# A change to a kernel

A Trainium2 kernel in raw Bass. Each change is traced through the code before it is run; then its result is given, and at the end why.

## The inputs

From the reference program:

~~~python
kernel_name = 'mk_conv_attn_hybrid_d2_conv_nchw128_r2_78ef41'
_drawn_inputs = setup_inputs
def setup_inputs(seed: int=0):
    np.random.seed(seed)
    _w = jnp.asarray
    def _rec_inputs():
        import jax
        import jax.numpy as jnp
        _gk = jax.random.key(seed)
        x = -0.0005207 + 1.001 * jax.random.normal(jax.random.fold_in(_gk, 1), (4, 64, 32, 32), jnp.float32)
        return x
    x = _rec_inputs()
    def _L0_conv_setup():
        import jax, jax.numpy as jnp
        import numpy as np
        B, C, H, W = (4, 64, 32, 32)
        MEDIA_C = 32
        key = jax.random.key(seed)
        ks = jax.random.split(key, 5)
        return {'x': jax.random.normal(ks[0], (B, C, H, W), dtype=jnp.float32), 'wq': jax.random.normal(ks[1], (MEDIA_C, C), dtype=jnp.float32) * (1.0 / np.sqrt(C)), 'wk': jax.random.normal(ks[2], (MEDIA_C, C), dtype=jnp.float32) * (1.0 / np.sqrt(C)), 'wv': jax.random.normal(ks[3], (MEDIA_C, C), dtype=jnp.float32) * (1.0 / np.sqrt(C)), 'wo': jax.random.normal(ks[4], (C, MEDIA_C), dtype=jnp.float32) * (1.0 / np.sqrt(MEDIA_C))}
    _L0_conv_all = _L0_conv_setup()
    _L0_conv_in = {k: v for k, v in _L0_conv_all.items() if k in ('wq', 'wk', 'wv', 'wo')}
    del _L0_conv_all
    def _L1_attn_setup():
        import jax, jax.numpy as jnp
        import numpy as np
        key = jax.random.key(seed)
        inputs = jax.random.normal(key, (4, 2048, 64), dtype=jnp.float32)
        return {'inputs': inputs}
    _L1_attn_all = _L1_attn_setup()
    _L1_attn_in = {k: v for k, v in _L1_attn_all.items() if k in ()}
    del _L1_attn_all
    def _L1_ffn_setup():
        import jax, jax.numpy as jnp
        import numpy as np
        B, N, D, C, E, K = (8, 4096, 64, 64, 8, 2)
        key = jax.random.key(seed)
        k0, k1, k2 = jax.random.split(key, 3)
        x = jax.random.normal(k0, (B, N, D), dtype=jnp.float32)
        router_w = jax.random.normal(k1, (D, E), dtype=jnp.float32) * 0.05
        router_b = jnp.zeros((E,), dtype=jnp.float32)
        expert_w = jax.random.normal(k2, (E, D, C), dtype=jnp.float32) * (1.0 / np.sqrt(D))
        expert_b = jnp.zeros((E, C), dtype=jnp.float32)
        return {'x': x, 'router_w': router_w, 'router_b': router_b, 'expert_w': expert_w, 'expert_b': expert_b}
    _L1_ffn_all = _L1_ffn_setup()
    _L1_ffn_in = {k: v for k, v in _L1_ffn_all.items() if k in ('router_w', 'router_b', 'expert_w', 'expert_b')}
    del _L1_ffn_all
    return {'x': x, 'L0_conv_wq': _L0_conv_in['wq'], 'L0_conv_wk': _L0_conv_in['wk'], 'L0_conv_wv': _L0_conv_in['wv'], 'L0_conv_wo': _L0_conv_in['wo'], 'L1_ffn_router_w': _L1_ffn_in['router_w'], 'L1_ffn_router_b': _L1_ffn_in['router_b'], 'L1_ffn_expert_w': _L1_ffn_in['expert_w'], 'L1_ffn_expert_b': _L1_ffn_in['expert_b']}
def setup_inputs(seed=0):
    import zlib
    import numpy as np
    out = dict(_drawn_inputs(seed))
    spreads = {'L1_ffn_router_b': (0.0, 0.1), 'L1_ffn_expert_b': (0.0, 0.274)}
    factors = {}
    for name, (base, spread) in spreads.items():
        noise = np.random.default_rng([zlib.crc32(name.encode()), seed]).standard_normal(out[name].shape)
        drawn = base * np.exp(spread * noise) if base else spread * noise
        out[name] = jnp.asarray(drawn.astype(out[name].dtype))
    for name, factor in factors.items():
        out[name] = (out[name] * factor).astype(out[name].dtype)
    return out
~~~

## The kernel

This version passes the check below. Parts that the changes do not touch are left out, as marked.

~~~python
from contextlib import ExitStack
import concourse.bass as bass
from concourse import mybir
ALU = mybir.AluOpType
ACT = mybir.ActivationFunctionType
AX = mybir.AxisListType
F32 = mybir.dt.float32
F32R = mybir.dt.float32r
F16 = mybir.dt.float16
P = 128
B, C, N, M, E = 4, 64, 1024, 32, 8
CHUNK = 512
T = N // P
EPS = 1e-5
ONE = M
ROW = 3 * M
# ... lines 17 to 22 stand in the diff
BODY = []
LAST = []
for j in range(T):
    BODY += [f"s{j}"] + [f"mx{i}" for i in MX_AT[j]] + {6: ["yT-"], 7: ["mrow"]}.get(j, [])
# ... lines 27 to 37 stand in the diff
    return ([n for n, b in uses if b == buf] or [None])[-1]
def col(tile):
    return (tile % 2) * CHUNK + (tile // 2) * P
def build(nc, x, wq, wk, wv, wo, rw, rb, ew, eb, out):
    ctx = ExitStack()
    with ctx:
        def sb(name, shape, dt=F32):
            return ctx.enter_context(nc.sbuf_tensor(name, shape, dt))
        def sem(name):
            return ctx.enter_context(nc.semaphore(name))
        ident = sb("ident", [P, P])
# ... lines 49 to 61 left out
        e1 = sb("e1", [P, E * C], F32R)
        e2 = sb("e2", [P, E * C], F32R)
# ... lines 64 to 67 left out
        eb_blk = sb("eb_blk", [T * E, T, C])
# ... lines 69 to 72 left out
        kst = sb("kst", [P, N], F32R)
# ... lines 74 to 95 left out
        tok2 = sb("tok2", [P, T, C])
        odiv = sb("odiv", [P, T, C])
        stats2 = sb("stats2", [P, T, 6])
        sm2 = sb("sm2", [P, 7, T])
        cen2 = sb("cen2", [P, T, C])
        wdup = sb("wdup", [P, T, 2, C])
        wst = sb("wst", [P, N], F32R)
# ... lines 103 to 106 left out
        cand2 = sb("cand2", [P, T, E])
        landing = sb("landing", [P, 1])
        pick1 = sb("pick1", [P, T, E])
        pick2 = sb("pick2", [P, T, E])
# ... lines 111 to 119 stand in the diff
        y = sb("y", [P, T, C])
        ob = sb("ob", [P, CHUNK])
        ring = ctx.enter_context(nc.psum_tensor("ring", [P, RING, 2, CHUNK], F32))
        acc1 = ctx.enter_context(nc.psum_tensor("acc1", [P, CHUNK], F32))
        acc2 = ctx.enter_context(nc.psum_tensor("acc2", [P, CHUNK], F32))
        s_fill = sem("ring_filled")
# ... lines 126 to 131 left out
        s_x = [sem(f"x_loaded{b}") for b in range(B)]
# ... lines 133 to 147 left out
        s_mrow = sem("maxrow_ready")
# ... lines 149 to 168 left out
        s_oT = sem("att2_read")
        s_t2 = sem("rinv2_ready")
        s_tk2 = sem("tok2_ready")
        s_ln2 = sem("ln2_step")
# ... lines 173 to 178 stand in the diff
        s_lg1 = sem("logits_first_part")
        s_lg = sem("logits_ready")
        s_top = sem("top2_step")
        s_gap = sem("logit_gap_ready")
        s_eg = sem("gap_exp_ready")
        s_gate = sem("gates_ready")
        s_gT = sem("gates_turned")
        s_gt = sem("gates_transposed")
        s_gb = sem("expert_bias_summed")
        s_gbs = sem("ybias_ready")
# ... lines 189 to 195 stand in the diff
        s_ob_free = sem("ob_free")
# ... lines 197 to 203 stand in the diff
        RELEASE.update({f"e{g}": (s_prod, T // 2, T // 2 + g + 1) for g in range(T // 2)})
        NEXT = {"q+", "k+", "vx+", "mrow", "po"} | {f"mx{i}" for i in range(T)} | {f"st{j}" for j in range(T)}
        def release(name, part, i):
            s, per, at = RELEASE[name]
            image = i + (part == "body" and name in NEXT) - (name == "yT-")
            return s, image * per + at
        def place(part, name, i):
            uses = {"first": FIRST, "body": BODY, "last": LAST}[part]
            idx = use(uses, name)
            k = uses[idx][1]
            before = last_use(uses[:idx], k)
            if part == "first":
                return k, idx, (before, "first", 0) if before else None
            if part == "body":
                before = (before, "body", i) if before else (last_use(BODY, k), "body", i - 1)
                return k, len(FIRST) + i * len(BODY) + idx, before
            before = (before, "last", B - 1) if before else (last_use(BODY, k), "body", B - 2)
            return k, len(FIRST) + (B - 1) * len(BODY) + idx, before
        class Steps:
            def __init__(self, engine, s, per_image, b):
                self.engine, self.s, self.per, self.base, self.n = engine, s, per_image, b * per_image, 0
            def then(self, instruction):
                self.n += 1
                instruction.then_inc(self.s, 1)
                self.engine.wait_ge(self.s, self.base + self.n)
            def end(self):
                assert self.n == self.per, (self.n, self.per)
        block = ctx.enter_context(nc.Block())
        @block.sync
        def _(sp):
# ... lines 234 to 243 left out
            for h in range(2):
                sp.dma_start(e_in[h * C:(h + 1) * C, :, :], ew.rearrange("e d c -> d e c")).then_inc(s_ew, 16)
                sp.dma_start(r_in[h * C:(h + 1) * C, :], rw).then_inc(s_ew, 16)
            sp.dma_start(rb_all[:, :], rb.rearrange("(a e) -> a e", a=1).to_broadcast([P, E])).then_inc(s_ew, 16)
            for t in range(T):
                sp.dma_start(eb_in[t * E:(t + 1) * E, :], eb).then_inc(s_ew, 16)
            for b in range(2, B):
                load_x(b)
            def store(b, image):
                sp.wait_ge(s_ob, b + 2)
                for h in range(2):
                    sp.dma_start(image[:, h * CHUNK:(h + 1) * CHUNK], ob[h * C:(h + 1) * C, :]).then_inc(s_out, 16)
                sp.wait_ge(s_out, 2 * 16 * (b + 1))
                sp.sem_inc(s_ob_free, 1)
            flat = out.rearrange("b c h w -> (b c) (h w)")
# ... lines 259 to 265 stand in the diff
            pool.memset(ident[:, :], 0.0).then_inc(s_pool, 1)
            pool.wait_ge(s_pool, 1)
            pool.affine_select(out=ident[:, :], in_=ident[:, :], compare_op=ALU.not_equal, fill=1.0, base=0,
# ... lines 269 to 273 left out
            pool.memset(minus_half[:, :], -0.5).then_inc(s_half, T // 2)
            pool.memset(y[:, :, :], 0.0).then_inc(s_y, 1)
            pool.memset(gate[:, T:2 * T, :], 0.0).then_inc(s_gbs, 1)
            pool.memset(xin[:, B, :], 0.0).then_inc(s_prod, T // 2)
            for e in range(E):
                last = pool.memset(ramp[:, :, e:e + 1], float(E - e))
# ... lines 280 to 286 left out
            def rstd(b, s_ve, s_rs, sm):
                pool.wait_ge(s_ve, b + 1)
                pool.tensor_tensor(sm[:, 3, :], sm[:, 2, :], minus_half[:, :], ALU.pow).then_inc(s_rs, 1)
            def split_x(b, slot):
                pool.wait_ge(s_xr, b + 1)
                first = xst[C:P, :]
                pool.tensor_tensor(first, slot, first.bitcast(F32), ALU.subtract).then_inc(s_xs, 1)
                pool.wait_ge(s_xs, b + 1)
            def split_qk(b):
                pool.wait_ge(s_qf, b)
                first = qst[M:2 * M, :]
                pool.tensor_tensor(first, qk_f[M:2 * M, :], first.bitcast(F32), ALU.subtract).then_inc(s_qks, 1)
                pool.wait_ge(s_qks, 2 * b + 1)
                pool.wait_ge(s_kf, b)
                first = kst[2 * M:3 * M, :]
                pool.tensor_tensor(first, qk_f[2 * M:3 * M, :], first.bitcast(F32), ALU.subtract).then_inc(s_qks, 1)
                pool.wait_ge(s_qks, 2 * b + 2)
# ... lines 304 to 317 stand in the diff
            pool.wait_ge(s_rs1, 1)
            split_qk(1)
            with pool.Fori(0, B - 1) as i:
                pool.wait_ge(s_y, i + 1)
                split_x(i + 2, xin[C:P, bass.ds(i + 2, 1), :].rearrange("p a n -> p (a n)"))
                rstd(i, s_ve2, s_rs2, sm2)
                rstd(i + 1, s_ve1, s_rs1, sm1)
                tree = Steps(pool, s_tree, 2 * (T // 2) + 1, i)
                sum_pair(i, 0, tree)
# ... lines 327 to 339 stand in the diff
                k, _, before = place(part, name, i)
                if before:
                    pe.wait_ge(*release(*before))
                return ring[:, k]
            def flat(buf):
                return buf.rearrange("p a n -> p (a n)")
            def project_qk(part, i, b, which, name):
# ... lines 347 to 349 left out
                for h in range(2):
                    rows = xst[:, h * CHUNK:(h + 1) * CHUNK]
                    pe.matmul(buf[0:ROW, h, :], w1[:, which].rearrange("p r m -> p (r m)"), rows, start=True, stop=False)
                    mm = pe.matmul(buf[0:ROW, h, :], w2[:, which].rearrange("p r m -> p (r m)"), rows, start=False, stop=True)
                mm.then_inc(s_fill, 1)
            def project_v(part, i, name):
                buf = take(part, name, i)
                for tile in range(T):
# ... lines 358 to 360 left out
                    mm = pe.matmul(buf[:, tile // 4, o:o + M + C], toks, vx2[:, :], start=False, stop=True)
                mm.then_inc(s_fill, 1)
            def max_scores(part, i, b, tile):
# ... lines 364 to 366 left out
                for h in range(2):
                    mm = pe.matmul(buf[:, h, :], kst[0:ROW, col(tile):col(tile) + P], qst[0:ROW, h * CHUNK:(h + 1) * CHUNK],
                                   start=True, stop=True)
                mm.then_inc(s_fill, 1)
            def max_row(part, i, b):
                buf = take(part, "mrow", i)
                pe.wait_ge(s_nm, 2 * (b + 1))
                for tile in range(T):
                    c = col(tile)
                    mm = pe.matmul(flat(buf)[0:ROW + 2, c:c + P], nmax[:, tile, :], ident_r[:, :], start=True, stop=True)
# ... lines 377 to 385 stand in the diff
            def weigh(acc, stationary, prob, j, s_p, s_sum, b):
                pe.wait_ge(s_p, T * b + j + 1)
                for h in range(2):
                    mm = pe.matmul(acc[h * C:(h + 1) * C, :], stationary[:, j, :], prob[:, j % 2, h * CHUNK:(h + 1) * CHUNK],
                                   start=(j == 0), stop=(j == T - 1))
                if j == T - 1:
                    mm.then_inc(s_sum, 1)
            def project_out(part, i, b):
                buf = take(part, "po", i)
                pe.wait_ge(s_agg, b + 1)
                for t in range(4):
                    o = (t % 2) * 2 * (C + 1)
                    mm = pe.matmul(buf[:, t // 2, o:o + 2 * (C + 1)], agg[:, t * P:(t + 1) * P],
                                   wo_blk[:, :, :].rearrange("p h c -> p (h c)"), start=True, stop=True)
                mm.then_inc(s_fill, 1)
            def u_transposed(b):
# ... lines 402 to 404 left out
                for which, bank in enumerate((acc1, acc2)):
                    for tile in range(T):
                        c = col(tile)
                        mm = pe.transpose(bank[:, :].bitcast(F16)[:, c:c + P],
                                          uhl[:, tile, which:which + 2, :].rearrange("p a c -> p (a c)"), ident_h[:, :])
                    mm.then_inc(s_uT, 1)
            def scores2(part, i, b, j):
# ... lines 412 to 415 left out
                for h in range(2):
                    pe.matmul(buf[:, h, :], z, zst[:, h * CHUNK:(h + 1) * CHUNK], start=True, stop=False)
                    mm = pe.matmul(buf[:, h, :], z, zsw[:, h * CHUNK:(h + 1) * CHUNK], start=False, stop=True)
                mm.then_inc(s_fill, 1)
            y_flat = y[:, :, :].rearrange("p t c -> p (t c)")
            def back_transposed(part, i, name, src, s_src, value):
                buf = take(part, name, i)
                pe.wait_ge(s_src, value)
                for t in range(4):
                    mm = pe.transpose(buf[:, 0, t * P:(t + 1) * P], src[:, t * P:(t + 1) * P], ident[:, :])
                mm.then_inc(s_fill, 1)
            def att2_transposed(b):
                pe.wait_ge(s_att2, b + 1)
# ... lines 429 to 444 stand in the diff
                                   start=True, stop=True)
                mm.then_inc(s_fill, 1)
            def experts(part, i, b, g):
                buf = take(part, f"e{g}", i)
                for h in range(2):
                    toks = wst[:, col(2 * g + h):col(2 * g + h) + P]
                    pe.matmul(buf[:, h, :], toks, e1[:, :], start=True, stop=False)
                    mm = pe.matmul(buf[:, h, :], toks, e2[:, :], start=False, stop=True)
                mm.then_inc(s_fill, 1)
            def gates_transposed(b):
                pe.wait_ge(s_oT, b + 1)
                pe.wait_ge(s_gate, b + 1)
                pe.transpose(acc2[:, 0:P], gate[:, :, :].rearrange("p t e -> p (t e)"), ident[:, :]).then_inc(s_gT, 1)
            def expert_bias(b):
                pe.wait_ge(s_gt, b + 1)
                pe.matmul(acc2[:, :], gate_t[:, :], eb_blk[:, :, :].rearrange("p t c -> p (t c)"),
                          start=True, stop=True).then_inc(s_gb, 1)
# ... lines 462 to 473 left out
                max_scores("first", 0, 0, tile)
# ... lines 475 to 489 left out
            with pe.Fori(0, B - 1) as i:
                for j in range(T):
                    scores2("body", i, i, j)
                    for tile in MX_AT[j]:
                        max_scores("body", i, i + 1, tile)
                    if j == 7:
                        max_row("body", i, i + 1)
                    if j:
                        weigh(acc2, u, prob2, j - 1, s_p2, s_av2, i)
                    if j == 6:
                        back_transposed("body", i, "yT-", y_flat, s_y, i + 1)
                scores1("body", i, i + 1, 0)
                weigh(acc2, u, prob2, T - 1, s_p2, s_av2, i)
                for j in range(1, T):
# ... lines 504 to 526 stand in the diff
                if j:
                    weigh(acc2, u, prob2, j - 1, s_p2, s_av2, b)
                if j == 6:
# ... lines 530 to 545 stand in the diff
                k, n, _ = place(part, name, i)
                act.wait_ge(s_fill, n + 1)
                return ring[:, k]
            def flat(buf):
                return buf.rearrange("p a n -> p (a n)")
            def round_x(slot):
                act.activation(xst[:, :], slot, ACT.Copy).then_inc(s_xr, 1)
            def round_q(part, i, name):
                act.activation(qst[0:ROW, :], flat(filled(part, name, i))[0:ROW, :], ACT.Copy).then_inc(s_qr, 1)
            def round_k(part, i, name):
                act.activation(kst[0:ROW, :], flat(filled(part, name, i))[0:ROW, :], ACT.Copy).then_inc(s_kr, 1)
            def keep_whole(part, i, name, rows, s):
                buf = filled(part, name, i)
                act.activation(qk_f[rows, :], flat(buf)[rows, :], ACT.Copy).then_inc(s, 1)
            def values(part, i, b, name):
                buf = filled(part, name, i)
                b4 = buf[:, :, 0:4 * (M + C)].rearrange("p a (t c) -> p a t c", c=M + C)
                act.activation(val[:, :, 0:M].rearrange("p (a t) c -> p a t c", a=2), b4[:, :, :, 0:M],
                               ACT.Copy).then_inc(s_vx, 1)
                act.wait_ge(s_tk1, b)
                act.activation(xt[:, :, :].rearrange("p (a t) c -> p a t c", a=2), b4[:, :, :, M:M + C],
# ... lines 567 to 574 stand in the diff
                act.activation(prob2[:, j % 2, :], flat(filled(part, f"s{j}", i)), ACT.Exp, bias=shift[:, :],
                               accum_out=rsum2[:, j:j + 1]).then_inc(s_p2, 1)
            def copy_sums(dst, src, s_sum, b, s_ready):
                act.wait_ge(s_sum, b + 1)
                act.activation(dst, src, ACT.Copy).then_inc(s_ready, 1)
            def copy_high(b):
                act.wait_ge(s_un, b + 1)
                act.activation(uhl[:, :, 2, :], u[:, :, :], ACT.Copy).then_inc(s_uh, 1)
# ... lines 583 to 590 stand in the diff
            def copy_gates(b):
                act.wait_ge(s_gT, b + 1)
                act.activation(gate_t[:, :], acc2[0:T * E, 0:P], ACT.Copy).then_inc(s_gt, 1)
            def result(part, name, i, image):
                buf = filled(part, name, i)
                act.wait_ge(s_ob_free, image + 1)
                act.activation(ob[:, :], buf[:, 0, :], ACT.Copy).then_inc(s_ob, 1)
# ... lines 598 to 600 left out
            for r in range(3):
                act.activation(w1[:, :, r, :], buf[:, 0, 0:2 * M].rearrange("p (a m) -> p a m", a=2), ACT.Copy).then_inc(s_wr1, 1)
# ... lines 603 to 619 left out
            values("first", 0, 1, "vx+")
            copy_high(0)
            stack_swapped(0)
            for b in range(2, B):
                act.wait_ge(s_x[b], 32)
            with act.Fori(0, B - 1) as i:
                for j in range(T - 1):
# ... lines 627 to 643 stand in the diff
                copy_gates(i)
                keep_whole("body", i, "k+", slice(2 * M, 3 * M), s_kf)
                values("body", i, i + 2, "vx+")
                copy_sums(ybias[:, :, :].rearrange("p t c -> p (t c)"), acc2[:, :], s_gb, i, s_gbs)
                copy_high(i + 1)
                stack_swapped(i + 1)
            b = B - 1
            for j in range(T):
                exp2("last", b, j)
# ... lines 653 to 663 stand in the diff
                k, n, _ = place(part, name, i)
                dve.wait_ge(s_fill, n + 1)
                return ring[:, k]
            def flat(buf):
                return buf.rearrange("p a n -> p (a n)")
            def wide(a, n):
                return a.unsqueeze(2).to_broadcast([P, T, n])
            def split_x(b, slot):
                dve.wait_ge(s_xr, b + 1)
                lo = xst[C:P, :]
                dve.tensor_tensor(lo, slot, lo.bitcast(F32), ALU.subtract).then_inc(s_xs, 1)
            def split_q(part, i, b):
                buf = filled(part, "q", i)
                dve.wait_ge(s_qr, b + 1)
                lo = qst[M:2 * M, :]
                dve.tensor_tensor(lo, flat(buf)[M:2 * M, :], lo.bitcast(F32), ALU.subtract).then_inc(s_qks, 1)
            def split_k(part, i, b):
                buf = filled(part, "k", i)
                dve.wait_ge(s_kr, b + 1)
                lo = kst[2 * M:3 * M, :]
                dve.tensor_tensor(lo, flat(buf)[2 * M:3 * M, :], lo.bitcast(F32), ALU.subtract).then_inc(s_qks, 1)
            def row_max(part, i, tile):
                dve.tensor_reduce(rowmax[:, tile:tile + 1], flat(filled(part, f"mx{tile}", i)), AX.X, ALU.max).then_inc(s_mx, 1)
            def negate_max(b):
                dve.wait_ge(s_mx, T * (b + 1))
                hi = nmax[:, :, ROW:ROW + 1]
                rm = rowmax[:, :].unsqueeze(2)
                dve.tensor_scalar(hi, rm, -1.0, None, ALU.mult).then_inc(s_nm, 1)
# ... lines 692 to 697 stand in the diff
                r4 = rinv1[:, :].rearrange("p (a t) -> p a t", a=2).unsqueeze(3)
                dve.reciprocal(r4, po[:, :, :, C:C + 1]).then_inc(s_t1, 1)
                dve.wait_ge(s_t1, b + 1)
                dve.tensor_tensor(tdiv[:, :, :].rearrange("p (a t) c -> p a t c", a=2), po[:, :, :, 0:C],
                                  r4.to_broadcast([P, 2, 4, C]), ALU.mult).then_inc(s_po, 1)
                dve.wait_ge(s_po, b + 1)
                dve.wait_ge(s_vx, 2 * b + 2)
                dve.tensor_tensor(tok1[:, :, :], tdiv[:, :, :], xt[:, :, :], ALU.add).then_inc(s_tk1, 1)
            def norm_stats(tok, s_tok, stats, sm, cen, s_ln, s_ve, s_cen, b):
                dve.wait_ge(s_tok, b + 1)
                ln = Steps(dve, s_ln, 3, b)
                for tile in range(T):
                    last = dve.bn_stats(stats[:, tile, :], tok[:, tile, :])
# ... lines 711 to 722 left out
            def normalize1(b):
                dve.wait_ge(s_cen1, b + 1)
                dve.wait_ge(s_rs1, b + 1)
                dve.tensor_tensor(u[:, :, :], cen1[:, :, :], wide(sm1[:, 3, :], C), ALU.mult).then_inc(s_un, 1)
                dve.wait_ge(s_un, b + 1)
                dve.tensor_copy(uhl[:, :, 0, :], u[:, :, :]).then_inc(s_uh1, 1)
                dve.wait_ge(s_uh1, b + 1)
                dve.tensor_tensor(uhl[:, :, 1, :], u[:, :, :], uhl[:, :, 0, :], ALU.subtract).then_inc(s_u, 1)
            def stack_u(b):
                dve.wait_ge(s_uT, 2 * b + 1)
                dve.tensor_copy(zst[:, :], acc1[:, :].bitcast(F16)).then_inc(s_z, 1)
            def tokens2(b):
                dve.wait_ge(s_p2, T * (b + 1))
                dve.reciprocal(rinv2[:, :], rsum2[:, :]).then_inc(s_t2, 1)
                dve.wait_ge(s_t2, b + 1)
                dve.wait_ge(s_o, b + 1)
                dve.tensor_tensor(odiv[:, :, :], acc2[:, :].rearrange("p (t c) -> p t c", c=C), wide(rinv2[:, :], C),
# ... lines 740 to 755 stand in the diff
                dve.tensor_tensor(lg_1[:, :, :], parts[:, :, 0, :],
                                  rb_all[:, :].unsqueeze(1).to_broadcast([P, T, E]), ALU.add).then_inc(s_lg1, 1)
                dve.wait_ge(s_lg1, b + 1)
                dve.tensor_tensor(lg[:, :, :], parts[:, :, 1, :], lg_1[:, :, :], ALU.add).then_inc(s_lg, 1)
                dve.wait_ge(s_lg, b + 1)
                top = Steps(dve, s_top, 9, b)
                dve.tensor_copy(landing[:, :], lg[:, 0, 0:1])
                for tile in range(T):
                    last = dve.max(top8[:, tile, :], lg[:, tile, :])
                top.then(last)
                dve.tensor_tensor(gm[:, 2, :], top8[:, :, 1], top8[:, :, 0], ALU.subtract).then_inc(s_gap, 1)
# ... lines 767 to 781 left out
                dve.tensor_tensor(pick2[:, :, :], pick2[:, :, :], wide(gm[:, 6, :], E), ALU.mult)
                top.then(dve.tensor_tensor(pick1[:, :, :], pick1[:, :, :], wide(gm[:, 5, :], E), ALU.mult))
                top.end()
                dve.tensor_tensor(gate[:, 0:T, :], pick1[:, :, :], pick2[:, :, :], ALU.add).then_inc(s_gate, 1)
            def weigh_experts(part, i, b, g):
                buf = filled(part, f"e{g}", i)
# ... lines 788 to 796 stand in the diff
            dve.memset(qst[ROW:ROW + 2, :].bitcast(F32), 1.0)
            dve.memset(shift[:, :], -SHIFT).then_inc(s_shift, 1)
            split_x(0, xin[C:P, 0, :])
            buf = filled("first", "w3", 0)
            dve.wait_ge(s_wr1, 4)
            dve.tensor_tensor(w2[:, :, :, :], buf[:, 0, 0:2 * M].rearrange("p (a m) -> p a m", a=2).unsqueeze(2)
                              .to_broadcast([P, 2, 3, M]), w1[:, :, :, :].bitcast(F32), ALU.subtract).then_inc(s_wts, 1)
            dve.memset(vx2[:, M:M + C].bitcast(F32), 0.0)
            dve.tensor_tensor(vx2[:, 0:M], buf[:, 0, 2 * M:3 * M], vx1[:, 0:M].bitcast(F32), ALU.subtract).then_inc(s_wts, 1)
# ... lines 806 to 810 left out
            dve.tensor_copy(ident_h[:, :], ident[:, :])
            split_q("first", 0, 0)
            split_k("first", 0, 0)
# ... lines 814 to 819 stand in the diff
            dve.tensor_tensor(r12[:, 1, :], r_in[:, :], r12[:, 0, :].bitcast(F32), ALU.subtract).then_inc(s_es, 1)
            dve.wait_ge(s_const, 5)
            dve.tensor_tensor(eb_blk[:, :, :], eb_in[:, :].unsqueeze(1).to_broadcast([T * E, T, C]),
                              tile_mask[:, :].unsqueeze(2).to_broadcast([T * E, T, C]), ALU.mult).then_inc(s_es, 1)
            tokens1("first", 0, 0)
            norm_stats(tok1, s_tk1, stats1, sm1, cen1, s_ln1, s_ve1, s_cen1, 0)
            normalize1(0)
            stack_u(0)
            with dve.Fori(0, B - 1) as i:
# ... lines 829 to 865 stand in the diff
    import numpy as _np
    import concourse.bacc as _bacc
    from concourse import mybir as _mybir
# ... lines 869 to 875 left out
    shape = inputs["x"].shape
# ... lines 877 to 879 left out
~~~

## The check

Each version is built for the chip and then run in the instruction-level simulator with its race detector on. The run must end, and the outputs must be finite and agree with the reference within bounds. A version can fail by a data race, a semaphore race, a deadlock, NaN or inf, wrong values, a read of memory that it has not written, or a refusal by the build. The simulator fills memory that was never written with NaN and refuses most reads of bytes that still belong to an earlier tile.

## Change 1, to the kernel above

~~~diff
--- before.py
+++ after.py
@@ -17,6 +17,10 @@
 ROOT_C = float(C) ** 0.5
 SHIFT = float(C) / 2
 RING = 3
+WHOLE = [(0, T)]
+HALVES = [(0, T // 2), (T // 2, T)]
+ON_POOL = [0, 2]
+SUM_ORDER = [1, 0, 3, 2]
 MX_AT = [[], [0, 1], [2, 3], [4], [5], [6], [7], []]
 FIRST = (["w3", "wo", "q", "k", "vx"] + [f"mx{i}" for i in range(T)] + ["mrow"] + [f"st{j}" for j in range(T)]
          + ["q+", "k+", "po", "vx+"])
@@ -27,11 +31,14 @@
     LAST += [f"s{j}"] + ["yT-"] * (j == 6)
 for j in range(T):
     BODY += [f"st{j}"] + {5: ["wT"], 7: ["rt"]}.get(j, [])
-BODY = [(name, (n + 2) % RING) for n, name in enumerate(BODY)]
-BODY += [("q+", 0), ("k+", 1), ("po", 2), ("e0", 0), ("vx+", 2), ("e1", 1), ("e2", 0), ("e3", 1)]
-LAST += ["wT", "rt", "e0", "e1", "e2", "e3", "yT"]
-LAST = [(name, (n + 2) % RING) for n, name in enumerate(LAST)]
+BODY = [(name, n % RING) for n, name in enumerate(BODY)]
+BODY += [("q+", 1), ("k+", 2), ("po", 0), ("e0", 1), ("e1", 0), ("vx+", 2), ("e3", 2), ("e2", 1)]
+LAST += ["wT2", "rt", "e0", "e1", "e2", "e3"]
+LAST = [(name, n % RING) for n, name in enumerate(LAST)]
 FIRST = [(name, n % RING) for n, name in enumerate(FIRST)]
+def chunks(a, piece):
+    lo, hi = piece
+    return a.rearrange("p (h n) -> p h n", h=2)[:, :, lo // 2 * P:hi // 2 * P]
 def use(uses, name):
     return [n for n, _ in uses].index(name)
 def last_use(uses, buf):
@@ -111,9 +118,9 @@
         gm = sb("gm", [P, 7, T])
         gate = sb("gate", [P, 2 * T, E])
         gate_t = sb("gate_t", [T * E, P])
-        prod = sb("prod", [P, T // 2, 2, E, C])
-        half = sb("half", [P, 2, E // 2, C])
-        quart = sb("quart", [P, 2, E // 4, C])
+        prod = sb("prod", [P, T // 2, E, 2, C])
+        half = sb("half", [P, E // 2, 2, C])
+        quart = sb("quart", [P, E // 4, 2, C])
         ysum = sb("ysum", [P, T, C])
         ybias = sb("ybias", [P, T, C])
         yres = sb("yres", [P, T, C])
@@ -173,6 +180,7 @@
         s_ve2 = sem("var2_ready")
         s_cen2 = sem("centered2_ready")
         s_rs2 = sem("rstd2_ready")
+        s_wT = sem("w_transposed")
         s_w = sem("w_ready")
         s_wr = sem("w_rounded")
         s_ws = sem("w_split")
@@ -189,7 +197,8 @@
         s_prod = sem("prods_ready")
         s_half = sem("prods_used")
         s_tree = sem("tree_step")
-        s_tail = sem("tail_step")
+        s_tail = sem("last_experts_summed")
+        s_yT = sem("last_y_turned")
         s_y = sem("y_ready")
         s_ob = sem("out_ready")
         s_out = sem("out_stored")
@@ -197,7 +206,7 @@
         RELEASE = {"w3": (s_wts, 3, 3), "wo": (s_wblk, 2, 2), "q": (s_qks, 2, 1), "k": (s_qks, 2, 2), "vx": (s_vx, 2, 2),
                    "q+": (s_qf, 1, 1), "k+": (s_kf, 1, 1), "vx+": (s_vx, 2, 4),
                    "mrow": (s_mrow, 2, 2), "po": (s_po, 1, 1),
-                   "wT": (s_ws, 1, 1), "rt": (s_lg, 1, 1), "yT": (s_ob, 1, 2), "yT-": (s_ob, 1, 2)}
+                   "wT": (s_ws, 1, 1), "wT2": (s_ws, 1, 2), "rt": (s_lg, 1, 1), "yT-": (s_ob, 1, 2)}
         RELEASE.update({f"mx{i}": (s_mx, T, i + 1) for i in range(T)})
         RELEASE.update({f"st{j}": (s_p1, T, j + 1) for j in range(T)})
         RELEASE.update({f"s{j}": (s_p2, T, j + 1) for j in range(T)})
@@ -259,7 +268,12 @@
             sp.sem_inc(s_ob_free, 2)
             with sp.Fori(0, B - 1) as i:
                 store(i, flat[bass.ds(i * C, C), :])
-            store(B - 1, flat[(B - 1) * C:B * C, :])
+            for half_sum in range(2):
+                sp.wait_ge(s_ob, B + 1 + half_sum)
+                lo, hi = half_sum * CHUNK // 2, (half_sum + 1) * CHUNK // 2
+                for h in range(2):
+                    sp.dma_start(flat[(B - 1) * C:B * C, h * CHUNK + lo:h * CHUNK + hi], ob[h * C:(h + 1) * C, lo:hi]).then_inc(s_out, 16)
+            sp.wait_ge(s_out, 2 * 16 * (B + 1))
         @block.gpsimd
         def _(pool):
             pool.memset(wo4[:, :, :], 0.0).then_inc(s_const, 1)
@@ -304,14 +318,14 @@
             def sum_pair(b, g, tree):
                 pool.wait_ge(s_prod, (T // 2) * (b + 1) + g + 1)
                 p = prod[:, g]
-                pool.tensor_tensor(half[:, :, :, :], p[:, :, 0:4, :], p[:, :, 4:8, :], ALU.add).then_inc(s_half, 1)
+                pool.tensor_tensor(half[:, :, :, :], p[:, 0:E // 2], p[:, E // 2:E], ALU.add).then_inc(s_half, 1)
                 pool.wait_ge(s_half, (T // 2) * (b + 1) + g + 1)
-                tree.then(pool.tensor_tensor(quart[:, :, :, :], half[:, :, 0:2, :], half[:, :, 2:4, :], ALU.add))
-                tree.then(pool.tensor_tensor(ysum[:, 2 * g:2 * g + 2, :], quart[:, :, 0, :], quart[:, :, 1, :], ALU.add))
-            def residual(b, tiles, tree):
-                tree.then(pool.tensor_tensor(yres[:, 0:tiles, :], ysum[:, 0:tiles, :], tok2[:, 0:tiles, :], ALU.add))
+                tree.then(pool.tensor_tensor(quart[:, :, :, :], half[:, 0:E // 4], half[:, E // 4:E // 2], ALU.add))
+                tree.then(pool.tensor_tensor(ysum[:, 2 * g:2 * g + 2, :], quart[:, 0], quart[:, 1], ALU.add))
+            def residual(b, tree):
+                tree.then(pool.tensor_tensor(yres[:, :, :], ysum[:, :, :], tok2[:, :, :], ALU.add))
                 pool.wait_ge(s_gbs, b + 2)
-                pool.tensor_tensor(y[:, 0:tiles, :], yres[:, 0:tiles, :], ybias[:, 0:tiles, :], ALU.add).then_inc(s_y, 1)
+                pool.tensor_tensor(y[:, :, :], yres[:, :, :], ybias[:, :, :], ALU.add).then_inc(s_y, 1)
             pool.wait_ge(s_const, 5)
             split_x(1, xin[C:P, 1, :])
             rstd(0, s_ve1, s_rs1, sm1)
@@ -327,13 +341,18 @@
                 split_qk(i + 2)
                 for g in range(1, T // 2):
                     sum_pair(i, g, tree)
-                residual(i, T, tree)
+                residual(i, tree)
                 tree.end()
-            rstd(B - 1, s_ve2, s_rs2, sm2)
-            tree = Steps(pool, s_tree, 2 * (T // 2) + 1, B - 1)
-            for g in range(T // 4):
-                sum_pair(B - 1, g, tree)
-            residual(B - 1, T // 2, tree)
+            b = B - 1
+            rstd(b, s_ve2, s_rs2, sm2)
+            for n, g in enumerate(ON_POOL):
+                pool.wait_ge(s_prod, (T // 2) * (b + 1) + g + 1)
+                pool.tensor_tensor(half[:, :, :, :], prod[:, g, 0:E // 2], prod[:, g, E // 2:E], ALU.add).then_inc(s_half, 1)
+                pool.wait_ge(s_half, (T // 2) * (b + 1) + n + 1)
+                pool.tensor_tensor(quart[:, :, :, :], half[:, 0:E // 4], half[:, E // 4:E // 2], ALU.add).then_inc(s_tree, 1)
+                pool.wait_ge(s_tree, b * (2 * (T // 2) + 1) + n + 1)
+                pool.tensor_tensor(ysum[:, 2 * g:2 * g + 2, :], quart[:, 0], quart[:, 1], ALU.add).then_inc(s_tail, 1)
+                pool.wait_ge(s_tail, n + 1)
         @block.tensor
         def _(pe):
             def take(part, name, i):
@@ -377,9 +396,9 @@
                 mm.then_inc(s_fill, 1)
             def scores1(part, i, b, j):
                 buf = take(part, f"st{j}", i)
+                if j == 0:
+                    pe.wait_ge(s_mrow, 2 * (b + 1))
                 for h in range(2):
-                    if j == 0:
-                        pe.wait_ge(s_mrow, 2 * b + h + 1)
                     mm = pe.matmul(buf[:, h, :], qst[0:ROW + 2, col(j):col(j) + P], kst[0:ROW + 2, h * CHUNK:(h + 1) * CHUNK],
                                    start=True, stop=True)
                 mm.then_inc(s_fill, 1)
@@ -429,16 +448,17 @@
                 for t in range(4):
                     mm = pe.transpose(acc2[:, t * P:(t + 1) * P], att2[:, t * P:(t + 1) * P], ident[:, :])
                 mm.then_inc(s_o, 1)
-            def w_transposed(part, i, b):
-                buf = take(part, "wT", i)
-                pe.wait_ge(s_w, b + 1)
-                for tile in range(T):
-                    c = col(tile)
-                    mm = pe.transpose(flat(buf)[:, c:c + P], wdup[:, tile].rearrange("p a c -> p (a c)"), ident[:, :])
-                mm.then_inc(s_fill, 1)
+            def w_transposed(part, i, b, pieces):
+                buf = take(part, "wT" if part == "body" else "wT2", i)
+                for n, (lo, hi) in enumerate(pieces):
+                    pe.wait_ge(s_w, b + n + 1)
+                    for tile in range(lo, hi):
+                        c = col(tile)
+                        mm = pe.transpose(flat(buf)[:, c:c + P], wdup[:, tile].rearrange("p a c -> p (a c)"), ident[:, :])
+                    mm.then_inc(s_fill if n == len(pieces) - 1 else s_wT, 1)
             def route(part, i, b):
                 buf = take(part, "rt", i)
-                pe.wait_ge(s_ws, b + 1)
+                pe.wait_ge(s_ws, b + (1 if part == "body" else len(HALVES)))
                 for tile in range(T):
                     toks = wst[:, col(tile):col(tile) + P]
                     mm = pe.matmul(buf[:, 0, tile * 2 * E:(tile + 1) * 2 * E], toks, r12[:, :, :].rearrange("p a e -> p (a e)"),
@@ -504,23 +524,23 @@
                     scores1("body", i, i + 1, j)
                     if j == 1:
                         att2_transposed(i)
+                    if j == 7:
+                        route("body", i, i)
                     weigh(acc1, val, prob1, j - 1, s_p1, s_av1, i + 1)
                     if j == 5:
-                        w_transposed("body", i, i)
-                    if j == 7:
-                        route("body", i, i)
+                        w_transposed("body", i, i, WHOLE)
                 project_qk("body", i, i + 2, 0, "q+")
                 weigh(acc1, val, prob1, T - 1, s_p1, s_av1, i + 1)
                 project_qk("body", i, i + 2, 1, "k+")
                 project_out("body", i, i + 1)
                 gates_transposed(i)
                 experts("body", i, i, 0)
+                experts("body", i, i, 1)
                 expert_bias(i)
                 project_v("body", i, "vx+")
-                experts("body", i, i, 1)
-                experts("body", i, i, 2)
                 experts("body", i, i, 3)
                 u_transposed(i + 1)
+                experts("body", i, i, 2)
             b = B - 1
             for j in range(T):
                 scores2("last", b, b, j)
@@ -530,16 +550,30 @@
                     back_transposed("last", b, "yT-", y_flat, s_y, b + 1)
             weigh(acc2, u, prob2, T - 1, s_p2, s_av2, b)
             att2_transposed(b)
-            w_transposed("last", b, b)
+            w_transposed("last", b, b, HALVES)
             route("last", b, b)
             experts("last", b, b, 0)
             experts("last", b, b, 1)
+            experts("last", b, b, 2)
             gates_transposed(b)
-            expert_bias(b)
-            experts("last", b, b, 2)
             experts("last", b, b, 3)
-            pe.wait_ge(s_tail, 2 * (T // 4) + 2)
-            back_transposed("last", b, "yT", y_flat, s_y, b + 2)
+            pe.wait_ge(s_tk2, B)
+            pe.wait_ge(s_gt, B)
+            for t in SUM_ORDER:
+                part_sum = acc1[:, t * P:(t + 1) * P]
+                pe.matmul(part_sum, tok2[:, 2 * t:2 * t + 2, :].rearrange("p h c -> p (h c)"), ident[:, :], start=True, stop=False)
+                pe.matmul(part_sum, eb_blk[:, 2 * t:2 * t + 2, :].rearrange("p h c -> p (h c)"), gate_t[:, :],
+                          start=False, stop=False)
+                if t in ON_POOL:
+                    pe.wait_ge(s_tail, ON_POOL.index(t) + 1)
+                    mm = pe.matmul(part_sum, ysum[:, 2 * t:2 * t + 2, :].rearrange("p h c -> p (h c)"), ident[:, :],
+                                   start=False, stop=True)
+                else:
+                    pe.wait_ge(s_prod, (T // 2) * B + t + 1)
+                    for e in range(E):
+                        mm = pe.matmul(part_sum, prod[:, t, e].rearrange("p h c -> p (h c)"), ident[:, :],
+                                       start=False, stop=(e == E - 1))
+                mm.then_inc(s_yT, 1)
         @block.scalar
         def _(act):
             def filled(part, name, i):
@@ -567,8 +601,7 @@
                                ACT.Copy).then_inc(s_vx, 1)
             def max_row(part, i):
                 buf = filled(part, "mrow", i)
-                for h in range(2):
-                    act.activation(kst[ROW:ROW + 2, h * CHUNK:(h + 1) * CHUNK], buf[ROW:ROW + 2, h, :], ACT.Copy).then_inc(s_mrow, 1)
+                act.activation(kst[ROW:ROW + 2, 0:CHUNK], buf[ROW:ROW + 2, 0, :], ACT.Copy).then_inc(s_mrow, 1)
             def exp1(part, i, j):
                 act.activation(prob1[:, j % 2, :], flat(filled(part, f"st{j}", i)), ACT.Exp).then_inc(s_p1, 1)
             def exp2(part, i, j):
@@ -583,8 +616,14 @@
             def stack_swapped(b):
                 act.wait_ge(s_uT, 2 * b + 2)
                 act.activation(zsw[:, :], acc2[:, :].bitcast(F16), ACT.Copy).then_inc(s_z, 1)
-            def round_w(part, i):
-                act.activation(wst[:, :], flat(filled(part, "wT", i)), ACT.Copy).then_inc(s_wr, 1)
+            def round_w(part, i, b, pieces):
+                k, used, _ = place(part, "wT" if part == "body" else "wT2", i)
+                for n, piece in enumerate(pieces):
+                    if n == len(pieces) - 1:
+                        act.wait_ge(s_fill, used + 1)
+                    else:
+                        act.wait_ge(s_wT, n + 1)
+                    act.activation(chunks(wst[:, :], piece), chunks(flat(ring[:, k]), piece), ACT.Copy).then_inc(s_wr, 1)
             def gap_exp(b):
                 act.wait_ge(s_gap, b + 1)
                 act.activation(gm[:, 3, :], gm[:, 2, :], ACT.Exp).then_inc(s_eg, 1)
@@ -627,17 +666,17 @@
                     exp2("body", i, j)
                     if j == 4:
                         round_x(xin[:, bass.ds(i + 2, 1), :].rearrange("p a n -> p (a n)"))
+                result("body", "yT-", i, i)
+                exp2("body", i, T - 1)
                 max_row("body", i)
-                exp2("body", i, T - 1)
-                result("body", "yT-", i, i)
                 exp1("body", i, 0)
                 copy_sums(att2[:, :], acc2[:, :], s_av2, i, s_att2)
                 for j in range(1, T):
                     exp1("body", i, j)
                     if j == 5:
-                        round_w("body", i)
+                        round_w("body", i, i, WHOLE)
+                round_q("body", i, "q+")
                 gap_exp(i)
-                round_q("body", i, "q+")
                 copy_sums(agg[:, :], acc1[:, :], s_av1, i + 1, s_agg)
                 keep_whole("body", i, "q+", slice(M, 2 * M), s_qf)
                 round_k("body", i, "k+")
@@ -653,11 +692,14 @@
                 if j == 7:
                     result("last", "yT-", b, b)
             copy_sums(att2[:, :], acc2[:, :], s_av2, b, s_att2)
-            round_w("last", b)
+            round_w("last", b, b, HALVES)
             gap_exp(b)
             copy_gates(b)
-            copy_sums(ybias[:, :, :].rearrange("p t c -> p (t c)"), acc2[:, :], s_gb, b, s_gbs)
-            result("last", "yT", b, b + 1)
+            act.wait_ge(s_ob_free, B + 1)
+            for half_sum in range(2):
+                act.wait_ge(s_yT, 2 * (half_sum + 1))
+                cols = slice(half_sum * CHUNK // 2, (half_sum + 1) * CHUNK // 2)
+                act.activation(ob[:, cols], acc1[:, cols], ACT.Copy).then_inc(s_ob, 1)
         @block.vector
         def _(dve):
             def filled(part, name, i):
@@ -692,6 +734,9 @@
                 dve.wait_ge(s_nm, 2 * b + 1)
                 dve.scalar_tensor_tensor(out=nmax[:, :, ROW + 1:ROW + 2], in0=rm, scalar=-1.0, in1=hi.bitcast(F32),
                                          op0=ALU.mult, op1=ALU.subtract).then_inc(s_nm, 1)
+            def max_row(part, i):
+                buf = filled(part, "mrow", i)
+                dve.tensor_copy(kst[ROW:ROW + 2, CHUNK:N], buf[ROW:ROW + 2, 1, :]).then_inc(s_mrow, 1)
             def tokens1(part, i, b):
                 buf = filled(part, "po", i)
                 po = buf[:, :, 0:4 * (C + 1)].rearrange("p a (t c) -> p a t c", c=C + 1)
@@ -740,16 +785,19 @@
                                   ALU.mult).then_inc(s_oT, 1)
                 dve.wait_ge(s_oT, b + 1)
                 dve.tensor_tensor(tok2[:, :, :], odiv[:, :, :], tok1[:, :, :], ALU.add).then_inc(s_tk2, 1)
-            def normalize2(b):
+            def normalize2(b, pieces):
                 dve.wait_ge(s_cen2, b + 1)
                 dve.wait_ge(s_rs2, b + 1)
-                dve.tensor_tensor(wdup[:, :, :, :], cen2[:, :, :].unsqueeze(2).to_broadcast([P, T, 2, C]),
-                                  sm2[:, 3, :].unsqueeze(2).unsqueeze(3).to_broadcast([P, T, 2, C]), ALU.mult).then_inc(s_w, 1)
-            def split_w(part, i, b):
-                buf = filled(part, "wT", i)
-                dve.wait_ge(s_wr, b + 1)
-                lo = wst[C:P, :]
-                dve.tensor_tensor(lo, flat(buf)[C:P, :], lo.bitcast(F32), ALU.subtract).then_inc(s_ws, 1)
+                for lo, hi in pieces:
+                    shape = [P, hi - lo, 2, C]
+                    dve.tensor_tensor(wdup[:, lo:hi, :, :], cen2[:, lo:hi, :].unsqueeze(2).to_broadcast(shape),
+                                      sm2[:, 3, lo:hi].unsqueeze(2).unsqueeze(3).to_broadcast(shape), ALU.mult).then_inc(s_w, 1)
+            def split_w(part, i, b, pieces):
+                k, _, _ = place(part, "wT" if part == "body" else "wT2", i)
+                for n, piece in enumerate(pieces):
+                    dve.wait_ge(s_wr, b + n + 1)
+                    lo = chunks(wst[C:P, :], piece)
+                    dve.tensor_tensor(lo, chunks(flat(ring[:, k])[C:P, :], piece), lo.bitcast(F32), ALU.subtract).then_inc(s_ws, 1)
             def top2(part, i, b):
                 buf = filled(part, "rt", i)
                 parts = buf[:, 0, 0:2 * T * E].rearrange("p (t a e) -> p t a e", a=2, e=E)
@@ -788,9 +836,9 @@
                 if g == 0:
                     dve.wait_ge(s_gate, b + 1)
                 dve.wait_ge(s_half, (T // 2) * b + g + 1)
-                gates = gate[:, 2 * g:2 * g + 2, :].rearrange("p t e -> p (t e)").unsqueeze(2).to_broadcast([P, 2 * E, C])
-                dve.tensor_tensor(prod[:, g].rearrange("p t e c -> p (t e) c"),
-                                  flat(buf).rearrange("p (x c) -> p x c", c=C), gates, ALU.mult).then_inc(s_prod, 1)
+                gates = gate[:, 2 * g:2 * g + 2, :].unsqueeze(3).to_broadcast([P, 2, E, C])
+                dve.tensor_tensor(prod[:, g].rearrange("p e h c -> p h e c"), buf.rearrange("p h (e c) -> p h e c", c=C),
+                                  gates, ALU.mult).then_inc(s_prod, 1)
             dve.wait_ge(s_const, 2)
             dve.tensor_copy(ident_r[:, :], ident[:, :])
             dve.tensor_tensor(vx1[:, M:M + C], ident[:, 0:C], ident[:, C:P], ALU.add).then_inc(s_wts, 1)
@@ -814,6 +862,7 @@
             for tile in range(T):
                 row_max("first", 0, tile)
             negate_max(0)
+            max_row("first", 0)
             dve.wait_ge(s_er, 2)
             dve.tensor_tensor(e2[:, :], e_in[:, :, :].rearrange("p e c -> p (e c)"), e1[:, :].bitcast(F32),
                               ALU.subtract).then_inc(s_es, 1)
@@ -829,37 +878,28 @@
                 for tile in range(T):
                     row_max("body", i, tile)
                 negate_max(i + 1)
+                max_row("body", i)
                 tokens2(i)
                 norm_stats(tok2, s_tk2, stats2, sm2, cen2, s_ln2, s_ve2, s_cen2, i)
-                normalize2(i)
-                split_w("body", i, i)
+                normalize2(i, WHOLE)
+                split_w("body", i, i, WHOLE)
                 top2("body", i, i)
                 tokens1("body", i, i + 1)
                 norm_stats(tok1, s_tk1, stats1, sm1, cen1, s_ln1, s_ve1, s_cen1, i + 1)
                 weigh_experts("body", i, i, 0)
+                normalize1(i + 1)
                 weigh_experts("body", i, i, 1)
-                normalize1(i + 1)
+                stack_u(i + 1)
                 weigh_experts("body", i, i, 2)
-                stack_u(i + 1)
                 weigh_experts("body", i, i, 3)
             b = B - 1
             tokens2(b)
             norm_stats(tok2, s_tk2, stats2, sm2, cen2, s_ln2, s_ve2, s_cen2, b)
-            normalize2(b)
-            split_w("last", b, b)
+            normalize2(b, HALVES)
+            split_w("last", b, b, HALVES)
             top2("last", b, b)
             for g in range(T // 2):
                 weigh_experts("last", b, b, g)
-            tail = Steps(dve, s_tail, 2 * (T // 4) + 2, 0)
-            for g in range(T // 4, T // 2):
-                dve.wait_ge(s_prod, (T // 2) * (b + 1) + g + 1)
-                for h in range(2):
-                    tail.then(dve.tensor_reduce(ysum[:, 2 * g + h, :], prod[:, g, h].rearrange("p e c -> p c e"), AX.X, ALU.add))
-            rest = slice(T // 2, T)
-            tail.then(dve.tensor_tensor(yres[:, rest, :], ysum[:, rest, :], tok2[:, rest, :], ALU.add))
-            dve.wait_ge(s_gbs, b + 2)
-            tail.then(dve.tensor_tensor(y[:, rest, :], yres[:, rest, :], ybias[:, rest, :], ALU.add))
-            tail.end()
 _INS = ["x", "L0_conv_wq", "L0_conv_wk", "L0_conv_wv", "L0_conv_wo", "L1_ffn_router_w", "L1_ffn_router_b",
         "L1_ffn_expert_w", "L1_ffn_expert_b"]
 def kernel(**inputs):
~~~

### Trace

1. Hunks in order.
- Constants: `WHOLE`, `HALVES`, `ON_POOL`, `SUM_ORDER`.
- Ring maps: `BODY` and `LAST` renumbered, `wT2` new, `yT` gone, `chunks` added.
- `prod`, `half`, `quart`: reordered, same sizes.
- Semaphores `s_wT` and `s_yT` are new; `s_tail` is repurposed.
- SP: the last store goes in two column halves.
- Pool: new layouts, and a tail summing pairs 0 and 2.
- PE: `scores1` wait, `w_transposed` in pieces, `route` moved, expert order, final sums in `acc1`.
- ACT: half of `max_row`, `round_w` in pieces, reordering, final copies from `acc1`.
- DVE: the other half of `max_row`, pieced `normalize2`/`split_w`, new `weigh_experts` views, reordering, old tail removed.

2. Does `BODY` match PE's issue order? There are 28 entries before `q+`: s0 at index 0, yT- at 15, mrow at 17, st0 at 18, wT at 24, rt at 27. PE issues st5, wT, st6, st7, rt, then q+, k+, po, e0, e1, vx+, e3, e2. `route` at j == 7 now follows `scores1` directly, as listed. The `s_fill` indices agree. `LAST` runs s0..s6, yT-, s7, wT2, rt, e0..e3, as PE issues it.

3. Slot chains, with numbers.
- Slot 0: yT- to st0 waits `s_ob >= i+1`; wT to rt `s_ws >= i+1`; rt to po `s_lg >= i+1`; po to e1 `s_po >= i+2`.
- Slot 1: q+ to e0 `s_qf >= i+2`; e0 to e2 `s_prod >= 4i+5`, where the memset gave the first 4.
- Slot 2: vx+ to e3 `s_vx >= 2i+6`, which is 4 from the first part plus 2(i+1).
- Last part: rt over yT- waits `s_ob >= 4`; e1 over wT2 `s_ws >= 5` (three body trips plus two pieces); e3 over e0 `s_prod >= 17`.

Every count is reachable, and each names the buffer's final reader.

4. At i = 0 the waits for s0, s1 and mx0 come to `s_prod >= 2, 3, 4`, met by the memset alone. What protects first-part po (slot 0), vx+ (slot 1) and k+ (slot 2)? s0 reads `zst`, which exists only after `tokens1` read po. It also reads `zsw`, which ACT writes after `values("first", 0, 1, "vx+")`; ACT is strict FIFO. For k+, `max_scores` needs image 1's split keys, made by `split_qk(1)` after `s_kf`. The wait lines inside `scores2` and `max_scores` are left out; the operands require them.

5. Does a cycle appear in the body?
- DVE `max_row` waits for mrow. mrow needs yT- issued (`s_y >= i+1`, from the prior trip) and s7 (slot 1 after s6, released by exp2 of 6). ACT now does `result` before exp2 of 7, and `s_ob_free` starts at 2, so trip 0 needs 1 and trip 2 needs store 0. No cycle.
- `normalize1` before e1 needs `s_rs1`; Pool's `rstd(i + 1, ...)` precedes `sum_pair`.
- e2 lies behind `u_transposed` on PE, while DVE does `stack_u` before e2. That order agrees.
- `top2` needs `s_eg`; `gap_exp` now follows `round_q`, whose q+ needs `s_p1` and the split x, neither depending on `top2`.

6. `s_mrow`: one ACT and one DVE increment per image; `scores1` waits `2 * (b + 1)`. ACT reads bank 0 of the slot and DVE bank 1, and they write disjoint columns of `kst`. Partition 96 starts both DVE operands. The next image's mrow is issued after these scores on PE. Clean.

7. Layout of the products. `prod[:, t, e]` is [128, 2, 64], so as stationary with `ident` it gives partition h*64+c, column token, the layout the old transpose of `y` gave. The bias uses `eb_blk` (64 x 128) against `gate_t` (64 x 128), also [128, 128]. The groups for t = 1, 0, 3, 2 run one after another, so a later `start=True` in the bank clears bits of finished groups only.

8. Tail counts. `s_half` reaches 17 and 18 and `s_tree` 28 and 29, matching the waits. `s_tail` 1 and 2 gate t = 0 and 2. `s_prod` 18 and 20 gate t = 1 and 3. `s_ob` goes 4, 5, 6; SP waits 5 and 6. `s_out` ends at 96 + 64 = 160, the waited value. `s_ob_free` reaches 5 after store 2. The counts hold.

9. `w_transposed("last", ..., HALVES)`: which banks? Tiles 0 to 3 go to columns 0, 512, 128, 640: columns 0:256 of both banks of slot 0. Tiles 4 to 7 go to columns 256:512 of the same two banks. After piece 0, `mm.then_inc(... s_wT, 1)` fires and ACT, waiting `act.wait_ge(s_wT, n + 1)`, reads `chunks(flat(ring[:, k]), piece)` on all partitions. PE then waits only `pe.wait_ge(s_w, b + n + 1)`, which is 5, raised by DVE's second `normalize2` piece. Nothing there depends on `s_wr` or `s_ws`. Are ACT's read of piece 0 and PE's write of piece 1 ordered by anything? No line does so. The bytes differ, but the banks and quadrants are the same.

10. The Trainium skill's page "PSUM — Partial Sum Buffer" states that two engines on one bank and quadrant at once raise `PSUM_COLLISION`, disjoint columns included, and that reads against reads count. So DVE's `split_w` of piece 0 (after `s_wr >= 4`) against PE's piece 1, and against ACT's round of piece 1, are further unordered pairs.

11. The same shape recurs at the end. After t = 1 and t = 0, `s_yT` is 2 and ACT copies `acc1[:, 0:256]`. PE goes straight on to t = 3 in `acc1[:, 384:512]`, gated by `s_tk2`, `s_gt` and `s_prod` only. `acc1` is one bank of 512 fp32. ACT's read and PE's writes are unordered, and likely simultaneous, since t = 3's first matmuls are ready at once.

12. Could the earlier code's style show such sharing to be harmless? The printed body keeps engines apart: `zst` from `acc1` and `zsw` from `acc2`, and whole-slot handoffs under `WHOLE`. Nothing printed closes steps 9 to 11.

13. Forecast: ring order, counts, layouts and values all hold, and no deadlock or unwritten read was found. The fault met first would be the bank conflict in slot 0 during the last image's pieced transposes, with a second in `acc1`. If only overlapping bytes were compared, the run would agree with the reference, so some chance of a pass remains.

Verdict before the run: it fails with a data race (chance of passing: 42 in 100).

### Result

The version failed with a data race.

~~~text
PsumBankConflict: PSUM bank conflict (core 0): Activation READ(ring) and the earlier PE WRITE(ring) both use PSUM bank 0, partitions 0-31, and nothing orders them: the earlier instruction is PE instruction #759 and engine Activation is only synchronized with PE instructions through #756.
Prior Instruction I-867 :  PE Matmult out=[dt.float32@ring_set+384:[[3072, 128], [1, 128]]] in=[dt.float32@ident_set:[[128, 128], [1, 128]], dt.float32@wdup_set+768:[[1024, 128], [1, 128]]] start_tensor_calc=True stop_tensor_calc=True is_transpose=True tile_size=(128, 128) tile_position=(0, 0) 
Current Instruction I-1149 : ACT Activation wait:S[w_transposed]>=1 out=[dt.float32r@wst_set:[[1024, 128], [512, 2], [1, 256]]] in=[dt.float32@ring_set:[[3072, 128], [512, 2], [1, 256]], 0, 1, 0] func=ActivationFunctionType.Copy  update:S[w_rounded]++1
~~~

## Trying a fix

Step 9 found this: `wait:S[w_transposed]>=1` is ACT's first piece, synchronized through PE #756, while PE #759 at `ring_set+384` is piece 1 in PSUM bank 0. Steps 10 and 11 give the siblings. Each piece needs its own bank; the final sums can use free `acc2`.

~~~diff
--- before.py
+++ after.py
@@ -40,4 +40,7 @@
     lo, hi = piece
     return a.rearrange("p (h n) -> p h n", h=2)[:, :, lo // 2 * P:hi // 2 * P]
+def packed(a, piece):
+    lo, hi = piece
+    return a[:, lo * P:hi * P].rearrange("p (h n) -> p h n", h=2)
 def use(uses, name):
     return [n for n, _ in uses].index(name)
@@ -454,5 +457,5 @@
                     pe.wait_ge(s_w, b + n + 1)
                     for tile in range(lo, hi):
-                        c = col(tile)
+                        c = (lo + (tile % 2) * ((hi - lo) // 2) + (tile - lo) // 2) * P
                         mm = pe.transpose(flat(buf)[:, c:c + P], wdup[:, tile].rearrange("p a c -> p (a c)"), ident[:, :])
                     mm.then_inc(s_fill if n == len(pieces) - 1 else s_wT, 1)
@@ -561,5 +564,5 @@
             pe.wait_ge(s_gt, B)
             for t in SUM_ORDER:
-                part_sum = acc1[:, t * P:(t + 1) * P]
+                part_sum = (acc1, acc2)[t // 2][:, t * P:(t + 1) * P]
                 pe.matmul(part_sum, tok2[:, 2 * t:2 * t + 2, :].rearrange("p h c -> p (h c)"), ident[:, :], start=True, stop=False)
                 pe.matmul(part_sum, eb_blk[:, 2 * t:2 * t + 2, :].rearrange("p h c -> p (h c)"), gate_t[:, :],
@@ -624,5 +627,5 @@
                     else:
                         act.wait_ge(s_wT, n + 1)
-                    act.activation(chunks(wst[:, :], piece), chunks(flat(ring[:, k]), piece), ACT.Copy).then_inc(s_wr, 1)
+                    act.activation(chunks(wst[:, :], piece), packed(flat(ring[:, k]), piece), ACT.Copy).then_inc(s_wr, 1)
             def gap_exp(b):
                 act.wait_ge(s_gap, b + 1)
@@ -700,5 +703,5 @@
                 act.wait_ge(s_yT, 2 * (half_sum + 1))
                 cols = slice(half_sum * CHUNK // 2, (half_sum + 1) * CHUNK // 2)
-                act.activation(ob[:, cols], acc1[:, cols], ACT.Copy).then_inc(s_ob, 1)
+                act.activation(ob[:, cols], (acc1, acc2)[half_sum][:, cols], ACT.Copy).then_inc(s_ob, 1)
         @block.vector
         def _(dve):
@@ -798,5 +801,5 @@
                     dve.wait_ge(s_wr, b + n + 1)
                     lo = chunks(wst[C:P, :], piece)
-                    dve.tensor_tensor(lo, chunks(flat(ring[:, k])[C:P, :], piece), lo.bitcast(F32), ALU.subtract).then_inc(s_ws, 1)
+                    dve.tensor_tensor(lo, packed(flat(ring[:, k])[C:P, :], piece), lo.bitcast(F32), ALU.subtract).then_inc(s_ws, 1)
             def top2(part, i, b):
                 buf = filled(part, "rt", i)
~~~

Tiles 0 to 3 now fill bank 0 of the slot and tiles 4 to 7 bank 1, so the unordered pairs of PE, ACT and DVE touch different banks. `wst` keeps its column order, and `WHOLE` gives the old columns. `acc2` is free once `s_gt` reaches `B`. No count or allocation changes. The risk is another fault in the reordered body or in the left-out waits, hidden so far. Chance of passing: 84 in 100.

The patched version passed the check.

The run confirms that the slot 0 conflict is gone and that no other fault shows; it was not run on a chip. The patch cures the fault by placing each piece in its own bank, with no wait added, and keeps the hand-over in halves. It gives up no overlap. The `acc2` hunk mends step 11's pair, but no run tested it alone. The printed lines show no further place to mend.

## Why change 1 failed

The deciding rule, in the message and on the Trainium skill's PSUM page, goes by bank and 32-partition quadrant, so disjoint columns do not help. Before the change, one `s_fill` after all eight transposes handed over the whole slot, and `back_transposed` did the same for the last `y`. A chip would be harmed when the accesses overlap: the page records `PSUM_COLLISION` and wrong data for colliding reads.

The trace in hindsight. The forecast was right. Step 9 decided it, with the columns, the banks and the missing order; step 10 supplied the rule that disjoint columns still conflict. The result settles the doubt of step 13 over whether only overlapping bytes are compared: bank and partitions are. The further pairs of step 10 and the `acc1` pair of step 11 were not reached by the failing run, and the patched version has none of them. Step 4 rested partly on wait lines left out of `scores2` and `max_scores`. Step 8's `s_half` totals start from the 4 that the printed `pool.memset(minus_half[:, :], -0.5).then_inc(s_half, T // 2)` gives, plus 4 for each of the three body trips.

To carry over. When a PSUM hand-off between engines is cut into pieces, map each piece through its column function to banks, and check that any two accesses by different engines to the same bank and 32-partition quadrant are ordered, even at other columns and even when both are reads. Otherwise, give them different banks or quadrants.
